# A change to a kernel

A Trainium2 kernel in raw Bass. Each change is traced through the code before it is run; then its result is given, and at the end why.

## The kernel

This version passes the check below. Parts that the changes do not touch are left out, as marked.

~~~python
from contextlib import ExitStack
import concourse.bass as bass
import numpy as np
from concourse import mybir
F32 = mybir.dt.float32
BF16 = mybir.dt.bfloat16
FP16 = mybir.dt.float16
I32 = mybir.dt.int32
ALU = mybir.AluOpType
ACT = mybir.ActivationFunctionType
AX_X = mybir.AxisListType.X
P = 128
EPS = 1e-5
def gnn_kernel(nc, x, src, dst, etype, eweight, w0, b0, gamma, beta, w1, wcomp, b1, out, x1_dram):
    N, D = x.shape
    E = src.shape[0]
    K = w1.shape[0]
    R = wcomp.shape[0]
    assert D == P
    TILES = -(-E // P)
    UNIT = 32
    TILES = -(-TILES // UNIT) * UNIT
    HB = -(-N // P)
    NTAIL = N - (HB - 1) * P
    NPAD = HB * P
    WIN = 12
    LAST_BASE = NPAD - WIN
    PASSES = -(-N // WIN) + 1
    KEYS = HB * WIN
    BATCH = 16
    NB = TILES // BATCH
    BW = BATCH * WIN
    TG = -(-TILES // P)
    TLAST = TILES - (TG - 1) * P
    FULL_ROWS = E // P - (TG - 1) * P
    REST = E % P
    HALF = 8
    RING = 2 * HALF
    GROUPS = P // R
    GT = TILES // GROUPS
    CT = 13
    CHUNKS = GT // CT
    assert GT % CT == 0 and CT * GROUPS * K <= 512 and TLAST == 32 and 0 < REST
    with ExitStack() as ctx:
        def sb(name, shape, dt):
            return ctx.enter_context(nc.sbuf_tensor(name, shape, dt))
        def ps(name, shape, dt=F32):
            return ctx.enter_context(nc.psum_tensor(name, shape, dt))
        def sem(name):
            return ctx.enter_context(nc.semaphore(name))
        ident = sb("ident", [P, P], F32)
        ones = sb("ones", [P, P], F32)
        iota_row = sb("iota_row", [P, P], FP16)
        iota_keys = sb("iota_keys", [P, KEYS], FP16)
        iota_blk = sb("iota_blk", [P, HB], F32)
        iota_win = sb("iota_win", [P, WIN], F32)
        win_ends = sb("win_ends", [1, PASSES], F32)
        part_id = sb("part_id", [P, 1], I32)
        rel_id = sb("rel_id", [P, 1], F32)
        X = sb("X", [P, HB, D], F32)
# ... lines 61 to 66 left out
        wblk = sb("wblk", [P, GROUPS, K], F32)
        ew_t = sb("ew_t", [P, TG, P], F32)
        base_t = sb("base_t", [P, TG], F32)
        max_t = sb("max_t", [P, TG], F32)
        rel = sb("rel", [P, TILES], F32)
        relw = sb("relw", [P, TILES], F32)
        ew = sb("ew", [P, TILES], F32)
        src_i = sb("src_i", [P, TILES], I32)
        ohw = sb("ohw", [P, TILES, WIN], BF16)
        zeros = sb("zeros", [P, P], BF16)
        base_row0 = sb("base_row0", [1, TG * P], F32)
        coef = sb("coef", [P, TILES, K], F32)
        base_row = sb("base_row", [1, TG * P], F32)
        span_row = sb("span_row", [1, TG * P], F32)
        base_i = sb("base_i", [1, TG * P], I32)
        span_max = sb("span_max", [1, 1], F32)
        npass_f = sb("npass_f", [1, 1], F32)
        npass_i = sb("npass_i", [1, 1], I32)
        dinv = sb("dinv", [P, HB], F32)
        Xs = sb("Xs", [P, HB, D], F32)
        OHS = 2 * BATCH
        stage0 = sb("stage0", [P, 2, 2, BATCH], F32)
        sums_all = sb("sums", [P, K * NPAD], F32)
        sums = sums_all[:, :].rearrange("p (k n) -> p k n", k=K)
        sum0 = sums_all[:, 0:NPAD]
        def inside(at, dt, *dims, space=sums_all, size=K * NPAD):
            words = -(-int(np.prod(dims)) * (4 if dt in (F32, I32) else 2) // 4)
            assert at + words <= size
            names = "abcd"[:len(dims)]
            view = space[:, at:at + words].bitcast(dt).rearrange(
                f"p ({' '.join(names)}) -> p {' '.join(names)}", **dict(zip(names, dims)))
            return view, at + words
        at = NPAD
        Xp = []
        for _ in range(3):
            part, at = inside(at, BF16, HB, D)
            Xp.append(part)
        counts, at = inside(at, BF16, 2, HB, BW)
        types, at = inside(at, I32, CT * P)
        oh_type, at = inside(at, F32, CT * P)
        dst_ti, at = inside(at, I32, TG, P)
        src_ti, at = inside(at, I32, TG, P)
        dst_t, at = inside(at, F32, TG, P)
        src_t, at = inside(at, F32, TG, P)
        rel_t, at = inside(at, F32, TG, P)
        hist_at = at
        oh_src, at = inside(at, BF16, OHS, P)
        oh_key, at = inside(at, BF16, OHS, KEYS)
        hist_lo, at = inside(hist_at, BF16, 16, P)
        oh_blk, at = inside(at, BF16, TILES, HB)
        idx = sb("idx", [P, 2, HALF], I32)
        ring_words = RING * D + RING * K * WIN
        rings = sb("rings", [P, ring_words], F32)
        G, at = inside(0, F32, RING, D, space=rings, size=ring_words)
        S, at = inside(at, F32, RING, K, WIN, space=rings, size=ring_words)
        keylo, at = inside(0, F32, 2, TILES, space=rings, size=ring_words)
        src_hi, at = inside(at, F32, TILES, space=rings, size=ring_words)
        valid, at = inside(at, F32, TILES, space=rings, size=ring_words)
        int_a, at = inside(at, I32, TILES, space=rings, size=ring_words)
        dst_lo, at = inside(at, F32, TILES, space=rings, size=ring_words)
        dst_hi, at = inside(at, F32, TILES, space=rings, size=ring_words)
        stats = sb("stats", [P, HB, 6], F32)
        mv = sb("mv", [P, HB, 2], F32)
        rstd = sb("rstd", [P, HB], F32)
# ... lines 131 to 133 left out
        Y = sb("Y", [P, HB, D], F32)
        ring_ps = [ps(f"ring_ps{i}", [P, 512]) for i in range(4)]
        z_ps = [ps(f"z_ps{i}", [P, 512]) for i in range(2)]
        misc = [ps(f"misc{i}", [P, 512]) for i in range(2)]
        s_iota = sem("s_iota")
        s_const = sem("s_const")
        s_pad = sem("s_pad")
        s_ldst = sem("s_ldst")
        s_lsrc = sem("s_lsrc")
        s_lew = sem("s_lew")
        s_lx = sem("s_lx")
        s_lw = sem("s_lw")
        s_types = sem("s_types")
        s_dve = sem("s_dve")
        s_tr = sem("s_tr")
        s_tab = sem("s_tab")
        s_prep = sem("s_prep")
        s_hist = sem("s_hist")
        s_histmm = sem("s_histmm")
        s_oht = sem("s_oht")
        s_cmm = sem("s_cmm")
        s_cev = sem("s_cev")
# ... lines 156 to 160 left out
        s_key = sem("s_key")
# ... lines 162 to 164 left out
        s_cnt = sem("s_cnt")
        s_z = sem("s_z")
        s_zadd = sem("s_zadd")
        s_zself = sem("s_zself")
        s_turn = sem("s_turn")
        s_y = sem("s_y")
        s_yev = sem("s_yev")
# ... lines 172 to 182 left out
        s_out = sem("s_out")
        s_ohw = sem("s_ohw")
        s_zero = sem("s_zero")
        def passes(eng):
            eng.wait_ge(s_prep, 1)
            return eng.value_load(npass_i[0:1, 0:1], min_val=1, max_val=PASSES)
        def block_rows(h):
            return P if h < HB - 1 else NTAIL
        def edges_by_tile(a):
            full = (TG - 1) * P * P
            return (a[0:full].rearrange("(g t p) -> t g p", t=P, p=P),
                    a[full:full + FULL_ROWS * P].rearrange("(t p) -> t p", p=P),
                    a[full + FULL_ROWS * P:E].rearrange("(t p) -> t p", t=1))
        block = ctx.enter_context(nc.Block())
        @block.sync
        def _(sp):
            def load_edges(tile, a, signal):
                main, rows, rest = edges_by_tile(a)
                sp.dma_start(tile[:, 0:TG - 1, :], main).then_inc(signal, 16)
                sp.dma_start(tile[0:FULL_ROWS, TG - 1, :], rows).then_inc(signal, 16)
                sp.dma_start(tile[FULL_ROWS:FULL_ROWS + 1, TG - 1, 0:REST], rest).then_inc(signal, 16)
            sp.wait_ge(s_pad, 1)
            load_edges(dst_ti, dst, s_ldst)
            load_edges(src_ti, src, s_lsrc)
            load_edges(ew_t, eweight.rearrange("e o -> (e o)"), s_lew)
            for c in range(CHUNKS):
                if c == 0:
                    sp.wait_ge(s_pad, 2)
                else:
                    sp.wait_ge(s_oht, c)
                for g in range(GROUPS):
                    e0 = (g * GT + c * CT) * P
                    n = min(CT * P, E - e0)
                    sp.dma_start(types[g * R:(g + 1) * R, 0:n],
                                 etype[e0:e0 + n].partition_broadcast(R)).then_inc(s_types, 16)
            sp.wait_ge(s_x1, 1)
            sp.dma_start(x1_dram[0:(HB - 1) * P, :].rearrange("(h p) f -> p h f", p=P),
                         Xs[:, 0:HB - 1, :]).then_inc(s_x1st, 16)
            sp.dma_start(x1_dram[(HB - 1) * P:N, :], Xs[0:NTAIL, HB - 1, :]).then_inc(s_x1st, 16)
            for h in range(HB):
                sp.wait_ge(s_outr, h + 1)
                n = block_rows(h)
                sp.dma_start(out[h * P:h * P + n, :], Y[0:n, h, :]).then_inc(s_out, 16)
            sp.wait_ge(s_out, 16 * HB)
        @block.gpsimd
        def _(pool):
            g = nc.gpsimd
            g.memset(dst_ti[:, TG - 1, :], -1)
            g.memset(src_ti[:, TG - 1, :], 0)
            g.memset(ew_t[:, TG - 1, :], 0.0).then_inc(s_pad, 1)
            g.memset(types[:, :], 0).then_inc(s_pad, 1)
            g.memset(X[:, HB - 1, :], 0.0)
            g.memset(wblk[:, :, :], 0.0).then_inc(s_pad, 1)
            g.memset(ones[:, :], 1.0)
            g.memset(zeros[:, :], 0.0)
            g.memset(ident[:, :], 0.0).then_inc(s_iota, 1)
            pool.wait_ge(s_iota, 1)
            g.affine_select(out=ident[:, :], in_=ident[:, :], compare_op=ALU.not_equal, fill=1.0, base=0,
                            pattern=[[-1, P]], channel_multiplier=1)
            g.memset(eps_c[:, :], EPS)
            imprecise = dict(allow_small_or_imprecise_dtypes=True)
            g.iota(iota_row[:, :], [[1, P]], base=0, channel_multiplier=0, **imprecise)
            g.iota(iota_keys[:, :], [[1, KEYS]], base=1, channel_multiplier=0, **imprecise)
            g.iota(iota_blk[:, :], [[1, HB]], base=0, channel_multiplier=0, **imprecise)
            g.iota(iota_win[:, :], [[1, WIN]], base=0, channel_multiplier=0, **imprecise)
            g.iota(win_ends[:, :], [[WIN, PASSES]], base=WIN, channel_multiplier=0, **imprecise)
            g.iota(part_id[:, :], [[0, 1]], base=0, channel_multiplier=1).then_inc(s_const, 1)
            n_pass = passes(pool)
            with pool.Fori(0, n_pass) as w:
                pool.wait_ge(s_key, w + 1)
                pool.sem_inc(s_turn)
                with pool.Fori(0, NB // 2) as i:
                    for b in range(2):
                        m = w * NB + i * 2 + b
                        pool.wait_ge(s_oh, (m + 1) * BATCH)
                        g.tensor_copy(stage0[:, b, :, :],
                                      keylo[:, :, bass.ds((i * 2 + b) * BATCH, BATCH)]).then_inc(s_stage0, 1)
            pool.wait_ge(s_zself, n_pass * TILES + 1)
            pool.sem_inc(s_turn)
            g.memset(sums_all[:, NPAD:], 0.0)
            pool.wait_ge(s_y, HB)
            g.memset(sum0, 0.0).then_inc(s_zero, 1)
            pool.wait_ge(s_x1st, 32)
            with pool.Fori(0, n_pass) as w:
                with pool.Fori(0, TILES // RING) as i:
                    for b in range(2):
                        pool.wait_ge(s_stage1, w * (TILES // HALF) + i * 2 + b + 1)
                        pool.sem_inc(s_turn)
                        for j in range(HALF):
                            q = b * HALF + j
                            g.indirect_dma_start(G[:, q, :], None, x1_dram[:, :],
                                                 bass.IndirectOffsetOnAxis(ap=idx[:, b, j:j + 1], axis=0)
                                                 ).then_inc(s_g[q], 16)
        @block.scalar
        def _(act):
# ... lines 278 to 285 left out
            act.dma_start(X[0:NTAIL, HB - 1, :], x[(HB - 1) * P:N, :]).then_inc(s_lx, 16)
            for g in range(GROUPS):
                act.dma_start(wblk[g * R:(g + 1) * R, g, :], wcomp).then_inc(s_lw, 16)
            act.wait_ge(s_histmm, TILES + 16)
            a.activation(dinv[:, :], misc[1][:, 0:HB], ACT.Sqrt, bias=ones[:, 0:1]).then_inc(s_deg, 1)
            act.wait_ge(s_xs, 1)
            a.copy(Xp[0][:, :, :], Xs[:, :, :]).then_inc(s_act, 1)
# ... lines 293 to 296 left out
                act.wait_ge(s_xT, q + 1)
                a.copy(sum0[:, 4 * q * P:(4 * q + n) * P], z_ps[q % 2][:, 0:n * P]).then_inc(s_xTc, 1)
            act.sem_inc(s_cnt, 4)
            n_pass = passes(act)
            with act.Fori(0, n_pass) as w:
                with act.Fori(0, NB // 2) as i:
                    for b in range(2):
# ... lines 304 to 331 left out
        def _(pe):
# ... lines 333 to 338 left out
                                    start=True, stop=True)
            last.then_inc(s_tr, 1)
            pe.wait_ge(s_lew, 48)
            for k, by_tile in enumerate((rel_t, src_t, dst_t, ew_t)):
                for g in range(TG):
                    n = P if g < TG - 1 else TLAST
                    last = t.transpose(ring_ps[k][:, g * P:g * P + n], by_tile[0:n, g, :], ident[0:n, 0:n])
                last.then_inc(s_tr, 1)
            pe.wait_ge(s_tab, 2)
            t.matmul(misc[1][:, 0:HB], zeros[:, :], zeros[:, 0:HB], start=True, stop=False,
                     skip_group_check=True)
            pe.sem_inc(s_histmm, 16)
            with pe.Fori(0, TILES // 16) as i:
                for j in range(16):
                    pe.wait_ge(s_hist, i * 16 + (16 + j + 1))
                    t.matmul(misc[1][:, 0:HB], hist_lo[:, j, :], oh_blk[:, bass.ds(i * 16 + j, 1), :],
                             start=False, stop=False, skip_group_check=True).then_inc(s_histmm, 1)
            pe.wait_ge(s_lw, 16 * (6 + GROUPS))
            for c in range(CHUNKS):
                pe.wait_ge(s_oht, c + 1)
                if c >= 1:
                    pe.wait_ge(s_cev, c)
                for j in range(CT):
                    last = t.matmul(misc[0][:, j * GROUPS * K:(j + 1) * GROUPS * K],
                                    oh_type[:, j * P:(j + 1) * P], wblk[:, :, :].rearrange("p g k -> p (g k)"),
                                    start=True, stop=True)
                last.then_inc(s_cmm, 1)
            pe.wait_ge(s_xs, 1)
# ... lines 367 to 376 left out
            def count(m, b, js=range(BATCH)):
                for j in js:
                    pe.wait_ge(s_oh, m * BATCH + (OHS + j + 1))
                    pe.wait_ge(s_cnt, m * BATCH + (j + 1))
                    t.matmul(ring_ps[j % 4][:, 0:KEYS], oh_src[:, b * BATCH + j, :],
                             oh_key[:, b * BATCH + j, :], start=True, stop=True).then_inc(s_cnt_mm, 1)
            def aggregate(m, b):
                pe.wait_ge(s_cnt, m * BATCH + (4 + BATCH))
                pe.wait_ge(s_zadd, m + 1)
                for h in range(HB):
                    for k in range(3):
                        last = t.matmul(z_ps[b][:, 0:BW], Xp[k][:, h, :], counts[:, b, h, :],
                                        start=(h == 0 and k == 0), stop=(h == HB - 1 and k == 2))
                last.then_inc(s_z, 1)
            n_pass = passes(pe)
            pe.wait_ge(s_act, 2)
            pe.wait_ge(s_xs, 3)
            with pe.Fori(0, n_pass) as w:
# ... lines 395 to 402 left out
                count(m + 1, 1)
                aggregate(m, 0)
                aggregate(m + 1, 1)
            pe.wait_ge(s_zself, n_pass * TILES + 1)
            for h in range(HB):
                if h >= 4:
                    pe.wait_ge(s_yev, h - 3)
# ... lines 410 to 440 left out
        @block.vector
        def _(dve):
            v = nc.vector
            chain = [0]
            def done(ins):
                chain[0] += 1
                ins.then_inc(s_dve, 1)
                dve.wait_ge(s_dve, chain[0])
            dve.wait_ge(s_const, 1)
            done(v.tensor_scalar(part_id[:, :], part_id[:, :], R - 1, None, ALU.bitwise_and))
            v.tensor_copy(rel_id[:, :], part_id[:, :])
            dve.wait_ge(s_ldst, 48)
            done(v.tensor_copy(dst_t[:, :, :], dst_ti[:, :, :]))
            done(v.tensor_scalar(rel_t[:, :, :], dst_t[:, :, :], 0.0, 8192.0, ALU.is_lt, ALU.mult))
# ... lines 455 to 470 left out
            done(v.tensor_reduce(npass_f[:, :], win_ends[:, :], AX_X, ALU.add))
            done(v.tensor_scalar(npass_f[:, :], npass_f[:, :], 1.0, None, ALU.add))
            v.tensor_copy(npass_i[:, :], npass_f[:, :]).then_inc(s_prep, 1)
            dve.wait_ge(s_tr, 4)
            cols = slice(0, TILES)
            v.tensor_copy(relw[:, :], ring_ps[0][:, cols])
            v.tensor_copy(rel[:, :], ring_ps[0][:, cols])
            v.tensor_copy(src_i[:, :], ring_ps[1][:, cols])
            done(v.tensor_copy(int_a[:, :], ring_ps[2][:, cols]))
            done(v.tensor_scalar(src_hi[:, :].bitcast(I32), int_a[:, :], 7, 31, ALU.logical_shift_right, ALU.bitwise_and))
            done(v.tensor_copy(dst_hi[:, :], src_hi[:, :].bitcast(I32)))
            done(v.tensor_scalar(int_a[:, :], int_a[:, :], 127, None, ALU.bitwise_and))
            done(v.tensor_copy(dst_lo[:, :], int_a[:, :]))
            done(v.tensor_scalar(int_a[:, :], src_i[:, :], 127, None, ALU.bitwise_and))
            done(v.tensor_copy(keylo[:, 1, :], int_a[:, :]))
            done(v.tensor_scalar(int_a[:, :], src_i[:, :], 7, None, ALU.logical_shift_right))
            done(v.tensor_copy(src_hi[:, :], int_a[:, :]))
            dve.wait_ge(s_tr, 5)
            done(v.tensor_copy(ew[:, :], ring_ps[3][:, cols]))
            done(v.tensor_tensor(oh_blk[:, :, :], iota_blk[:, :].unsqueeze(1).to_broadcast([P, TILES, HB]),
                                 dst_hi[:, :].unsqueeze(2).to_broadcast([P, TILES, HB]), ALU.is_equal)
                 )
            dve.sem_inc(s_tab, 1)
            dve.sem_inc(s_hist, 16)
            with dve.Fori(0, TILES // 16) as i:
                for j in range(16):
                    if j == 0:
                        dve.wait_ge(s_histmm, i * 16 + 16)
                    v.tensor_scalar(hist_lo[:, j, :], iota_row[:, :], dst_lo[:, bass.ds(i * 16 + j, 1)], None,
                                    ALU.is_equal).then_inc(s_hist, 1)
            for c in range(CHUNKS):
                dve.wait_ge(s_types, 16 * GROUPS * (c + 1))
                if c >= 1:
                    dve.wait_ge(s_cmm, c)
                v.tensor_scalar(oh_type[:, :], types[:, :], rel_id[:, :], None, ALU.is_equal).then_inc(s_oht, 1)
                dve.wait_ge(s_cmm, c + 1)
                for g in range(GROUPS):
                    t0 = g * GT + c * CT
                    last = v.tensor_tensor(
                        coef[:, t0:t0 + CT, :],
                        misc[0][:, 0:CT * GROUPS * K].rearrange("p (j g k) -> p j g k", g=GROUPS, k=K)[:, :, g, :],
                        ew[:, t0:t0 + CT].unsqueeze(2).to_broadcast([P, CT, K]), ALU.mult)
                last.then_inc(s_cev, 1)
            dve.wait_ge(s_deg, 1)
            done(v.reciprocal(dinv[:, :], dinv[:, :]))
            dve.wait_ge(s_lx, 32)
# ... lines 517 to 519 left out
            v.tensor_tensor(Y[:, :, :], Xs[:, :, :], Xp[0][:, :, :], ALU.subtract).then_inc(s_xs, 1)
            dve.wait_ge(s_act, 2)
            v.tensor_tensor(Xp[2][:, :, :], Y[:, :, :], Xp[1][:, :, :], ALU.subtract).then_inc(s_xs, 1)
            n_pass = passes(dve)
            def next_windows():
                v.tensor_scalar(relw[:, :], relw[:, :], float(-WIN), None, ALU.add).then_inc(s_ohw, 1)
                v.tensor_scalar(base_row[:, :], base_row[:, :], float(WIN), float(LAST_BASE),
                                ALU.add, ALU.min).then_inc(s_ohw, 1)
            def first_windows():
                done(v.tensor_copy(relw[:, :], rel[:, :]))
                done(v.tensor_copy(base_row[:, :], base_row0[:, :]))
            def one_hots(m, b):
                dve.wait_ge(s_stage0, m + 1)
                dve.wait_ge(s_cnt_mm, (m + 1) * BATCH)
                for j in range(BATCH):
                    q = b * BATCH + j
                    v.tensor_scalar(oh_src[:, q, :], iota_row[:, :], stage0[:, b, 1, j:j + 1], None, ALU.is_equal)
                    v.tensor_scalar(oh_key[:, q, :], iota_keys[:, :], stage0[:, b, 0, j:j + 1], None,
                                    ALU.is_equal).then_inc(s_oh, 1)
            def add_batch(w, i, b):
                m = w * NB + i * 2 + b
                for j in range(BATCH):
                    tile = (i * 2 + b) * BATCH + j
                    at = v.value_load(base_i[0:1, bass.ds(tile, 1)], min_val=0, max_val=LAST_BASE)
                    if j == 0:
                        dve.wait_ge(s_z, m + 3)
                    dve.wait_ge(s_zself, w * TILES + tile + 1)
                    ins = v.tensor_tensor(sum0[:, bass.ds(at, WIN)], sum0[:, bass.ds(at, WIN)],
                                          z_ps[b][:, j * WIN:(j + 1) * WIN], ALU.add)
                    ins.then_inc(s_zself, 1)
                dve.wait_ge(s_zself, w * TILES + (tile + 2))
                dve.sem_inc(s_zadd, 1)
            dve.sem_inc(s_zadd, 2)
            dve.sem_inc(s_zself, 1)
            dve.sem_inc(s_oh, OHS)
            dve.wait_ge(s_xTc, -(-HB // 4))
            with dve.Fori(0, n_pass) as w:
                v.tensor_scalar(valid[:, :], relw[:, :], 0.0, None, ALU.is_ge).then_inc(s_ohw, 1)
                v.scalar_tensor_tensor(keylo[:, 0, :], src_hi[:, :], float(WIN), relw[:, :], ALU.mult,
                                       ALU.add).then_inc(s_ohw, 1)
                dve.wait_ge(s_ohw, w * 6 + 2)
                v.scalar_tensor_tensor(valid[:, :], relw[:, :], float(WIN - 1), valid[:, :], ALU.is_le,
                                       ALU.mult).then_inc(s_ohw, 1)
                dve.wait_ge(s_ohw, w * 6 + 3)
                v.scalar_tensor_tensor(keylo[:, 0, :], keylo[:, 0, :], 1.0, valid[:, :], ALU.add,
                                       ALU.mult).then_inc(s_key, 1)
                one_hots(w * NB, 0)
# ... lines 567 to 572 left out
                add_batch(w, NB // 2 - 1, 0)
                add_batch(w, NB // 2 - 1, 1)
                next_windows()
                dve.wait_ge(s_ohw, w * 6 + 5)
                v.tensor_copy(base_i[:, :], base_row[:, :]).then_inc(s_ohw, 1)
                dve.wait_ge(s_ohw, w * 6 + 6)
                dve.sem_inc(s_turn)
            dve.wait_ge(s_lw, 16 * (6 + GROUPS))
            for h in range(HB):
                dve.wait_ge(s_y, h + 1)
# ... lines 583 to 606 left out
                                       ALU.subtract, ALU.mult)
            last.then_inc(s_x1, 1)
            dve.wait_ge(s_zero, 1)
            first_windows()
            done(v.tensor_copy(base_i[:, :], base_row[:, :]))
            dve.sem_inc(s_add, 4)
            with dve.Fori(0, n_pass) as w:
                v.tensor_tensor(ohw[:, :, :], relw[:, :].unsqueeze(2).to_broadcast([P, TILES, WIN]),
                                iota_win[:, :].unsqueeze(1).to_broadcast([P, TILES, WIN]),
                                ALU.is_equal).then_inc(s_tab, 1)
                dve.wait_ge(s_tab, w + 3)
                dve.sem_inc(s_turn)
                with dve.Fori(0, TILES // RING) as i:
                    for b in range(2):
# ... lines 621 to 626 left out
                            ALU.mult).then_inc(s_S, 1)
                    for j in range(RING):
                        tile = i * RING + j
                        at = v.value_load(base_i[0:1, bass.ds(tile, 1)], min_val=0, max_val=LAST_BASE)
                        dve.wait_ge(s_mm, w * TILES + tile + (RING + 1))
                        dve.wait_ge(s_add, w * TILES + tile + 4)
                        v.tensor_tensor(sums[:, :, bass.ds(at, WIN)], sums[:, :, bass.ds(at, WIN)],
                                        ring_ps[j % 4][:, 0:K * WIN].rearrange("p (k j) -> p k j", j=WIN),
                                        ALU.add).then_inc(s_add, 1)
                dve.wait_ge(s_add, (w + 1) * TILES + 4)
                v.tensor_scalar(relw[:, :], relw[:, :], float(-WIN), None, ALU.add).then_inc(s_key, 1)
                v.tensor_scalar(base_row[:, :], base_row[:, :], float(WIN), float(LAST_BASE),
                                ALU.add, ALU.min).then_inc(s_key, 1)
                dve.wait_ge(s_key, n_pass + w * 3 + 2)
                v.tensor_copy(base_i[:, :], base_row[:, :]).then_inc(s_key, 1)
                dve.wait_ge(s_key, n_pass + w * 3 + 3)
                dve.sem_inc(s_turn)
            for h in range(HB):
                dve.wait_ge(s_y, HB + 2 + h + 1)
                ins = v.tensor_tensor(Y[:, h, :], ring_ps[h % 4][:, 0:D], b1_all[:, :], ALU.add)
# ... lines 647 to 656 left out
_INS = ['x', 'src', 'dst', 'edge_type_32', 'edge_weight1', 'L0_gnn_W', 'L0_gnn_b', 'L0_gnn_gamma',
        'L0_gnn_beta', 'L1_gnn_weight', 'L1_gnn_w_comp', 'L1_gnn_bias_param']
_OUTS = [((3125, 128), 'float32')]
def kernel(**inputs):
# ... lines 661 to 666 left out
    for name in _INS:
        a = _np.ascontiguousarray(inputs[name])
        arrays[f"in_{name}_dram"] = a
        args.append(nc.dram_tensor(f"in_{name}_dram", a.shape, _mybir.dt.from_np(a.dtype), kind="ExternalInput").ap())
    for i, (shape, dtype) in enumerate(_OUTS):
        dt = _mybir.dt.from_np(_np.dtype(dtype))
        args.append(nc.dram_tensor(f"out_{i}_dram", shape, dt, kind="ExternalOutput").ap())
    args.append(nc.dram_tensor("x1_dram", _OUTS[0][0], _mybir.dt.float32, kind="Internal").ap())
# ... lines 675 to 679 left out
~~~

## The check

Each version is built for the chip and then run in the instruction-level simulator with its race detector on. The run must end, and the outputs must be finite and agree with the reference within bounds. A version can fail by a data race, a semaphore race, a deadlock, NaN or inf, wrong values, a read of memory that it has not written, or a refusal by the build. The simulator fills memory that was never written with NaN and refuses most reads of bytes that still belong to an earlier tile.

## Change 1, to the kernel above

~~~diff
--- before.py
+++ after.py
@@ -38,9 +38,11 @@
     RING = 2 * HALF
     GROUPS = P // R
     GT = TILES // GROUPS
-    CT = 13
+    CT = 8
     CHUNKS = GT // CT
-    assert GT % CT == 0 and CT * GROUPS * K <= 512 and TLAST == 32 and 0 < REST
+    CW = CT * GROUPS * K
+    TYPE_SLOTS = 3
+    assert GT % CT == 0 and CW <= 512 and TLAST == 32 and 0 < REST
     with ExitStack() as ctx:
         def sb(name, shape, dt):
             return ctx.enter_context(nc.sbuf_tensor(name, shape, dt))
@@ -83,7 +85,8 @@
         npass_f = sb("npass_f", [1, 1], F32)
         npass_i = sb("npass_i", [1, 1], I32)
         dinv = sb("dinv", [P, HB], F32)
-        Xs = sb("Xs", [P, HB, D], F32)
+        Xs_all = sb("Xs", [P, HB * D], F32)
+        Xs = Xs_all[:, :].rearrange("p (h f) -> p h f", h=HB)
         OHS = 2 * BATCH
         stage0 = sb("stage0", [P, 2, 2, BATCH], F32)
         sums_all = sb("sums", [P, K * NPAD], F32)
@@ -102,18 +105,21 @@
             part, at = inside(at, BF16, HB, D)
             Xp.append(part)
         counts, at = inside(at, BF16, 2, HB, BW)
-        types, at = inside(at, I32, CT * P)
-        oh_type, at = inside(at, F32, CT * P)
-        dst_ti, at = inside(at, I32, TG, P)
-        src_ti, at = inside(at, I32, TG, P)
-        dst_t, at = inside(at, F32, TG, P)
-        src_t, at = inside(at, F32, TG, P)
-        rel_t, at = inside(at, F32, TG, P)
+        types, at = inside(at, I32, TYPE_SLOTS, CT * P)
+        oh_type, at = inside(at, F32, 2, CT * P)
         hist_at = at
         oh_src, at = inside(at, BF16, OHS, P)
         oh_key, at = inside(at, BF16, OHS, KEYS)
-        hist_lo, at = inside(hist_at, BF16, 16, P)
-        oh_blk, at = inside(at, BF16, TILES, HB)
+        HS = 16
+        ITEMS = TG * WIN
+        hist_lo, at = inside(hist_at, BF16, HS, P)
+        hist_blk, at = inside(at, BF16, ITEMS, HB)
+        is_node, at = inside(at, BF16, 2, WIN, P)
+        dst_ti, at = inside(0, I32, TG, P, space=Xs_all, size=HB * D)
+        src_ti, at = inside(at, I32, TG, P, space=Xs_all, size=HB * D)
+        dst_t, at = inside(at, F32, TG, P, space=Xs_all, size=HB * D)
+        src_t, at = inside(at, F32, TG, P, space=Xs_all, size=HB * D)
+        rel_t, at = inside(at, F32, TG, P, space=Xs_all, size=HB * D)
         idx = sb("idx", [P, 2, HALF], I32)
         ring_words = RING * D + RING * K * WIN
         rings = sb("rings", [P, ring_words], F32)
@@ -123,8 +129,11 @@
         src_hi, at = inside(at, F32, TILES, space=rings, size=ring_words)
         valid, at = inside(at, F32, TILES, space=rings, size=ring_words)
         int_a, at = inside(at, I32, TILES, space=rings, size=ring_words)
-        dst_lo, at = inside(at, F32, TILES, space=rings, size=ring_words)
-        dst_hi, at = inside(at, F32, TILES, space=rings, size=ring_words)
+        node_cnt, at = inside(at, F32, ITEMS, space=rings, size=ring_words)
+        node_i, at = inside(at, I32, ITEMS, space=rings, size=ring_words)
+        node_bits, at = inside(at, I32, ITEMS, space=rings, size=ring_words)
+        node_lo, at = inside(at, F32, ITEMS, space=rings, size=ring_words)
+        node_hi, at = inside(at, F32, ITEMS, space=rings, size=ring_words)
         stats = sb("stats", [P, HB, 6], F32)
         mv = sb("mv", [P, HB, 2], F32)
         rstd = sb("rstd", [P, HB], F32)
@@ -135,6 +144,7 @@
         ring_ps = [ps(f"ring_ps{i}", [P, 512]) for i in range(4)]
         z_ps = [ps(f"z_ps{i}", [P, 512]) for i in range(2)]
         misc = [ps(f"misc{i}", [P, 512]) for i in range(2)]
+        coef_ps = [misc[0], ring_ps[3]]
         s_iota = sem("s_iota")
         s_const = sem("s_const")
         s_pad = sem("s_pad")
@@ -143,8 +153,9 @@
         s_lew = sem("s_lew")
         s_lx = sem("s_lx")
         s_lw = sem("s_lw")
-        s_types = sem("s_types")
+        s_types = [sem(f"s_types{i}") for i in range(TYPE_SLOTS)]
         s_dve = sem("s_dve")
+        s_loop = sem("s_loop")
         s_tr = sem("s_tr")
         s_tab = sem("s_tab")
         s_prep = sem("s_prep")
@@ -165,7 +176,6 @@
         s_cnt = sem("s_cnt")
         s_z = sem("s_z")
         s_zadd = sem("s_zadd")
-        s_zself = sem("s_zself")
         s_turn = sem("s_turn")
         s_y = sem("s_y")
         s_yev = sem("s_yev")
@@ -183,6 +193,7 @@
         s_out = sem("s_out")
         s_ohw = sem("s_ohw")
         s_zero = sem("s_zero")
+        s_relid = sem("s_relid")
         def passes(eng):
             eng.wait_ge(s_prep, 1)
             return eng.value_load(npass_i[0:1, 0:1], min_val=1, max_val=PASSES)
@@ -205,16 +216,15 @@
             load_edges(dst_ti, dst, s_ldst)
             load_edges(src_ti, src, s_lsrc)
             load_edges(ew_t, eweight.rearrange("e o -> (e o)"), s_lew)
+            sp.wait_ge(s_pad, 2)
             for c in range(CHUNKS):
-                if c == 0:
-                    sp.wait_ge(s_pad, 2)
-                else:
-                    sp.wait_ge(s_oht, c)
+                if c >= TYPE_SLOTS:
+                    sp.wait_ge(s_oht, c - TYPE_SLOTS + 1)
                 for g in range(GROUPS):
                     e0 = (g * GT + c * CT) * P
                     n = min(CT * P, E - e0)
-                    sp.dma_start(types[g * R:(g + 1) * R, 0:n],
-                                 etype[e0:e0 + n].partition_broadcast(R)).then_inc(s_types, 16)
+                    sp.dma_start(types[g * R:(g + 1) * R, c % TYPE_SLOTS, 0:n],
+                                 etype[e0:e0 + n].partition_broadcast(R)).then_inc(s_types[c % TYPE_SLOTS], 16)
             sp.wait_ge(s_x1, 1)
             sp.dma_start(x1_dram[0:(HB - 1) * P, :].rearrange("(h p) f -> p h f", p=P),
                          Xs[:, 0:HB - 1, :]).then_inc(s_x1st, 16)
@@ -230,7 +240,7 @@
             g.memset(dst_ti[:, TG - 1, :], -1)
             g.memset(src_ti[:, TG - 1, :], 0)
             g.memset(ew_t[:, TG - 1, :], 0.0).then_inc(s_pad, 1)
-            g.memset(types[:, :], 0).then_inc(s_pad, 1)
+            g.memset(types[:, :, :], 0).then_inc(s_pad, 1)
             g.memset(X[:, HB - 1, :], 0.0)
             g.memset(wblk[:, :, :], 0.0).then_inc(s_pad, 1)
             g.memset(ones[:, :], 1.0)
@@ -247,6 +257,13 @@
             g.iota(iota_win[:, :], [[1, WIN]], base=0, channel_multiplier=0, **imprecise)
             g.iota(win_ends[:, :], [[WIN, PASSES]], base=WIN, channel_multiplier=0, **imprecise)
             g.iota(part_id[:, :], [[0, 1]], base=0, channel_multiplier=1).then_inc(s_const, 1)
+            pool.wait_ge(s_relid, 1)
+            for c in range(CHUNKS):
+                pool.wait_ge(s_types[c % TYPE_SLOTS], 16 * GROUPS * (c // TYPE_SLOTS + 1))
+                if c >= 2:
+                    pool.wait_ge(s_cmm, c - 1)
+                g.tensor_scalar(oh_type[:, c % 2, :], types[:, c % TYPE_SLOTS, :], rel_id[:, :], None,
+                                ALU.is_equal).then_inc(s_oht, 1)
             n_pass = passes(pool)
             with pool.Fori(0, n_pass) as w:
                 pool.wait_ge(s_key, w + 1)
@@ -257,7 +274,7 @@
                         pool.wait_ge(s_oh, (m + 1) * BATCH)
                         g.tensor_copy(stage0[:, b, :, :],
                                       keylo[:, :, bass.ds((i * 2 + b) * BATCH, BATCH)]).then_inc(s_stage0, 1)
-            pool.wait_ge(s_zself, n_pass * TILES + 1)
+            pool.wait_ge(s_zadd, n_pass * NB + 2)
             pool.sem_inc(s_turn)
             g.memset(sums_all[:, NPAD:], 0.0)
             pool.wait_ge(s_y, HB)
@@ -286,7 +303,8 @@
             act.dma_start(X[0:NTAIL, HB - 1, :], x[(HB - 1) * P:N, :]).then_inc(s_lx, 16)
             for g in range(GROUPS):
                 act.dma_start(wblk[g * R:(g + 1) * R, g, :], wcomp).then_inc(s_lw, 16)
-            act.wait_ge(s_histmm, TILES + 16)
+            n_pass = passes(act)
+            act.wait_ge(s_histmm, n_pass * ITEMS + HS)
             a.activation(dinv[:, :], misc[1][:, 0:HB], ACT.Sqrt, bias=ones[:, 0:1]).then_inc(s_deg, 1)
             act.wait_ge(s_xs, 1)
             a.copy(Xp[0][:, :, :], Xs[:, :, :]).then_inc(s_act, 1)
@@ -297,7 +315,6 @@
                 act.wait_ge(s_xT, q + 1)
                 a.copy(sum0[:, 4 * q * P:(4 * q + n) * P], z_ps[q % 2][:, 0:n * P]).then_inc(s_xTc, 1)
             act.sem_inc(s_cnt, 4)
-            n_pass = passes(act)
             with act.Fori(0, n_pass) as w:
                 with act.Fori(0, NB // 2) as i:
                     for b in range(2):
@@ -339,28 +356,28 @@
                                     start=True, stop=True)
             last.then_inc(s_tr, 1)
             pe.wait_ge(s_lew, 48)
-            for k, by_tile in enumerate((rel_t, src_t, dst_t, ew_t)):
+            for k, by_tile in enumerate((rel_t, src_t, ew_t)):
                 for g in range(TG):
                     n = P if g < TG - 1 else TLAST
                     last = t.transpose(ring_ps[k][:, g * P:g * P + n], by_tile[0:n, g, :], ident[0:n, 0:n])
                 last.then_inc(s_tr, 1)
-            pe.wait_ge(s_tab, 2)
+            n_pass = passes(pe)
             t.matmul(misc[1][:, 0:HB], zeros[:, :], zeros[:, 0:HB], start=True, stop=False,
                      skip_group_check=True)
-            pe.sem_inc(s_histmm, 16)
-            with pe.Fori(0, TILES // 16) as i:
-                for j in range(16):
-                    pe.wait_ge(s_hist, i * 16 + (16 + j + 1))
-                    t.matmul(misc[1][:, 0:HB], hist_lo[:, j, :], oh_blk[:, bass.ds(i * 16 + j, 1), :],
+            pe.sem_inc(s_histmm, HS)
+            with pe.Fori(0, n_pass) as w:
+                for q in range(ITEMS):
+                    pe.wait_ge(s_hist, w * ITEMS + (q + 1))
+                    t.matmul(misc[1][:, 0:HB], hist_lo[:, q % HS, :], hist_blk[:, q, :],
                              start=False, stop=False, skip_group_check=True).then_inc(s_histmm, 1)
             pe.wait_ge(s_lw, 16 * (6 + GROUPS))
             for c in range(CHUNKS):
                 pe.wait_ge(s_oht, c + 1)
-                if c >= 1:
-                    pe.wait_ge(s_cev, c)
+                if c >= 2:
+                    pe.wait_ge(s_cev, c - 1)
                 for j in range(CT):
-                    last = t.matmul(misc[0][:, j * GROUPS * K:(j + 1) * GROUPS * K],
-                                    oh_type[:, j * P:(j + 1) * P], wblk[:, :, :].rearrange("p g k -> p (g k)"),
+                    last = t.matmul(coef_ps[c % 2][:, j * GROUPS * K:(j + 1) * GROUPS * K],
+                                    oh_type[:, c % 2, j * P:(j + 1) * P], wblk[:, :, :].rearrange("p g k -> p (g k)"),
                                     start=True, stop=True)
                 last.then_inc(s_cmm, 1)
             pe.wait_ge(s_xs, 1)
@@ -388,7 +405,7 @@
                         last = t.matmul(z_ps[b][:, 0:BW], Xp[k][:, h, :], counts[:, b, h, :],
                                         start=(h == 0 and k == 0), stop=(h == HB - 1 and k == 2))
                 last.then_inc(s_z, 1)
-            n_pass = passes(pe)
+            pe.wait_ge(s_cev, CHUNKS)
             pe.wait_ge(s_act, 2)
             pe.wait_ge(s_xs, 3)
             with pe.Fori(0, n_pass) as w:
@@ -403,7 +420,7 @@
                 count(m + 1, 1)
                 aggregate(m, 0)
                 aggregate(m + 1, 1)
-            pe.wait_ge(s_zself, n_pass * TILES + 1)
+            pe.wait_ge(s_zadd, n_pass * NB + 2)
             for h in range(HB):
                 if h >= 4:
                     pe.wait_ge(s_yev, h - 3)
@@ -441,14 +458,22 @@
         @block.vector
         def _(dve):
             v = nc.vector
-            chain = [0]
-            def done(ins):
-                chain[0] += 1
-                ins.then_inc(s_dve, 1)
-                dve.wait_ge(s_dve, chain[0])
+            class Chain:
+                def __init__(self, signal):
+                    self.signal, self.n = signal, 0
+                def restart(self):
+                    dve.sem_inc(s_turn)
+                    dve.sem_clear(self.signal)
+                    self.n = 0
+                def done(self, ins):
+                    self.n += 1
+                    ins.then_inc(self.signal, 1)
+                    dve.wait_ge(self.signal, self.n)
+            done = Chain(s_dve).done
+            loop = Chain(s_loop)
             dve.wait_ge(s_const, 1)
             done(v.tensor_scalar(part_id[:, :], part_id[:, :], R - 1, None, ALU.bitwise_and))
-            v.tensor_copy(rel_id[:, :], part_id[:, :])
+            v.tensor_copy(rel_id[:, :], part_id[:, :]).then_inc(s_relid, 1)
             dve.wait_ge(s_ldst, 48)
             done(v.tensor_copy(dst_t[:, :, :], dst_ti[:, :, :]))
             done(v.tensor_scalar(rel_t[:, :, :], dst_t[:, :, :], 0.0, 8192.0, ALU.is_lt, ALU.mult))
@@ -471,46 +496,52 @@
             done(v.tensor_reduce(npass_f[:, :], win_ends[:, :], AX_X, ALU.add))
             done(v.tensor_scalar(npass_f[:, :], npass_f[:, :], 1.0, None, ALU.add))
             v.tensor_copy(npass_i[:, :], npass_f[:, :]).then_inc(s_prep, 1)
-            dve.wait_ge(s_tr, 4)
+            n_pass = passes(dve)
+            dve.wait_ge(s_tr, 2)
+            item = [P, TG, WIN]
+            with dve.Fori(0, n_pass) as w:
+                loop.restart()
+                for g in range(TG):
+                    eq = is_node[:, g % 2, :, :]
+                    loop.done(v.tensor_tensor(eq, rel_t[:, g, :].unsqueeze(1).to_broadcast([P, WIN, P]),
+                                              iota_win[:, :].unsqueeze(2).to_broadcast([P, WIN, P]), ALU.is_equal))
+                    last = v.tensor_reduce(node_cnt[:, g * WIN:(g + 1) * WIN], eq, AX_X, ALU.add)
+                loop.done(last)
+                loop.done(v.tensor_tensor(node_i[:, :].rearrange("p (g j) -> p g j", g=TG),
+                                          base_t[:, :].unsqueeze(2).to_broadcast(item),
+                                          iota_win[:, :].unsqueeze(1).to_broadcast(item), ALU.add))
+                loop.done(v.tensor_scalar(node_bits[:, :], node_i[:, :], 127, None, ALU.bitwise_and))
+                loop.done(v.tensor_copy(node_lo[:, :], node_bits[:, :]))
+                loop.done(v.tensor_scalar(node_bits[:, :], node_i[:, :], 7, None, ALU.logical_shift_right))
+                loop.done(v.tensor_copy(node_hi[:, :], node_bits[:, :]))
+                dve.wait_ge(s_histmm, w * ITEMS + HS)
+                loop.done(v.tensor_tensor(hist_blk[:, :, :], node_hi[:, :].unsqueeze(2).to_broadcast([P, ITEMS, HB]),
+                                          iota_blk[:, :].unsqueeze(1).to_broadcast([P, ITEMS, HB]), ALU.is_equal))
+                for q in range(ITEMS):
+                    if q % HS == 0 and q:
+                        dve.wait_ge(s_histmm, w * ITEMS + (q + HS))
+                    v.tensor_scalar(hist_lo[:, q % HS, :], iota_row[:, :], node_lo[:, q:q + 1],
+                                    node_cnt[:, q:q + 1], ALU.is_equal, ALU.mult).then_inc(s_hist, 1)
+                v.tensor_scalar(rel_t[:, :, :], rel_t[:, :, :], float(-WIN), None, ALU.add)
+                loop.done(v.tensor_scalar(base_t[:, :], base_t[:, :], float(WIN), float(LAST_BASE), ALU.add, ALU.min))
+            dve.wait_ge(s_tr, 3)
             cols = slice(0, TILES)
             v.tensor_copy(relw[:, :], ring_ps[0][:, cols])
             v.tensor_copy(rel[:, :], ring_ps[0][:, cols])
-            v.tensor_copy(src_i[:, :], ring_ps[1][:, cols])
-            done(v.tensor_copy(int_a[:, :], ring_ps[2][:, cols]))
-            done(v.tensor_scalar(src_hi[:, :].bitcast(I32), int_a[:, :], 7, 31, ALU.logical_shift_right, ALU.bitwise_and))
-            done(v.tensor_copy(dst_hi[:, :], src_hi[:, :].bitcast(I32)))
-            done(v.tensor_scalar(int_a[:, :], int_a[:, :], 127, None, ALU.bitwise_and))
-            done(v.tensor_copy(dst_lo[:, :], int_a[:, :]))
+            done(v.tensor_copy(src_i[:, :], ring_ps[1][:, cols]))
             done(v.tensor_scalar(int_a[:, :], src_i[:, :], 127, None, ALU.bitwise_and))
             done(v.tensor_copy(keylo[:, 1, :], int_a[:, :]))
             done(v.tensor_scalar(int_a[:, :], src_i[:, :], 7, None, ALU.logical_shift_right))
             done(v.tensor_copy(src_hi[:, :], int_a[:, :]))
-            dve.wait_ge(s_tr, 5)
-            done(v.tensor_copy(ew[:, :], ring_ps[3][:, cols]))
-            done(v.tensor_tensor(oh_blk[:, :, :], iota_blk[:, :].unsqueeze(1).to_broadcast([P, TILES, HB]),
-                                 dst_hi[:, :].unsqueeze(2).to_broadcast([P, TILES, HB]), ALU.is_equal)
-                 )
-            dve.sem_inc(s_tab, 1)
-            dve.sem_inc(s_hist, 16)
-            with dve.Fori(0, TILES // 16) as i:
-                for j in range(16):
-                    if j == 0:
-                        dve.wait_ge(s_histmm, i * 16 + 16)
-                    v.tensor_scalar(hist_lo[:, j, :], iota_row[:, :], dst_lo[:, bass.ds(i * 16 + j, 1)], None,
-                                    ALU.is_equal).then_inc(s_hist, 1)
+            dve.wait_ge(s_tr, 4)
+            done(v.tensor_copy(ew[:, :], ring_ps[2][:, cols]))
             for c in range(CHUNKS):
-                dve.wait_ge(s_types, 16 * GROUPS * (c + 1))
-                if c >= 1:
-                    dve.wait_ge(s_cmm, c)
-                v.tensor_scalar(oh_type[:, :], types[:, :], rel_id[:, :], None, ALU.is_equal).then_inc(s_oht, 1)
                 dve.wait_ge(s_cmm, c + 1)
-                for g in range(GROUPS):
-                    t0 = g * GT + c * CT
-                    last = v.tensor_tensor(
-                        coef[:, t0:t0 + CT, :],
-                        misc[0][:, 0:CT * GROUPS * K].rearrange("p (j g k) -> p j g k", g=GROUPS, k=K)[:, :, g, :],
-                        ew[:, t0:t0 + CT].unsqueeze(2).to_broadcast([P, CT, K]), ALU.mult)
-                last.then_inc(s_cev, 1)
+                part = slice(c * CT, (c + 1) * CT)
+                v.tensor_tensor(coef[:, :, :].rearrange("p (g t) k -> p g t k", g=GROUPS)[:, :, part, :],
+                                coef_ps[c % 2][:, 0:CW].rearrange("p (t g k) -> p g t k", g=GROUPS, k=K),
+                                ew[:, :].rearrange("p (g t) -> p g t", g=GROUPS)[:, :, part].unsqueeze(3)
+                                .to_broadcast([P, GROUPS, CT, K]), ALU.mult).then_inc(s_cev, 1)
             dve.wait_ge(s_deg, 1)
             done(v.reciprocal(dinv[:, :], dinv[:, :]))
             dve.wait_ge(s_lx, 32)
@@ -520,14 +551,15 @@
             v.tensor_tensor(Y[:, :, :], Xs[:, :, :], Xp[0][:, :, :], ALU.subtract).then_inc(s_xs, 1)
             dve.wait_ge(s_act, 2)
             v.tensor_tensor(Xp[2][:, :, :], Y[:, :, :], Xp[1][:, :, :], ALU.subtract).then_inc(s_xs, 1)
-            n_pass = passes(dve)
             def next_windows():
-                v.tensor_scalar(relw[:, :], relw[:, :], float(-WIN), None, ALU.add).then_inc(s_ohw, 1)
-                v.tensor_scalar(base_row[:, :], base_row[:, :], float(WIN), float(LAST_BASE),
-                                ALU.add, ALU.min).then_inc(s_ohw, 1)
-            def first_windows():
-                done(v.tensor_copy(relw[:, :], rel[:, :]))
-                done(v.tensor_copy(base_row[:, :], base_row0[:, :]))
+                v.tensor_scalar(relw[:, :], relw[:, :], float(-WIN), None, ALU.add)
+                loop.done(v.tensor_scalar(base_row[:, :], base_row[:, :], float(WIN), float(LAST_BASE),
+                                          ALU.add, ALU.min))
+                loop.done(v.tensor_copy(base_i[:, :], base_row[:, :]))
+            def starts(tile, n):
+                return nc.values_load_multi_w_load_instructions(
+                    base_i[0:1, bass.ds(tile, n)], engines=[mybir.EngineType.DVE], min_val=0, max_val=LAST_BASE,
+                    skip_runtime_bounds_check_because="clamped to 0..LAST_BASE when made")[1]
             def one_hots(m, b):
                 dve.wait_ge(s_stage0, m + 1)
                 dve.wait_ge(s_cnt_mm, (m + 1) * BATCH)
@@ -538,29 +570,28 @@
                                     ALU.is_equal).then_inc(s_oh, 1)
             def add_batch(w, i, b):
                 m = w * NB + i * 2 + b
+                at = []
+                for j0 in range(0, BATCH, HALF):
+                    at += starts((i * 2 + b) * BATCH + j0, HALF)
+                dve.wait_ge(s_zadd, m + 2)
+                loop.restart()
+                dve.wait_ge(s_z, m + 3)
                 for j in range(BATCH):
-                    tile = (i * 2 + b) * BATCH + j
-                    at = v.value_load(base_i[0:1, bass.ds(tile, 1)], min_val=0, max_val=LAST_BASE)
-                    if j == 0:
-                        dve.wait_ge(s_z, m + 3)
-                    dve.wait_ge(s_zself, w * TILES + tile + 1)
-                    ins = v.tensor_tensor(sum0[:, bass.ds(at, WIN)], sum0[:, bass.ds(at, WIN)],
+                    ins = v.tensor_tensor(sum0[:, bass.ds(at[j], WIN)], sum0[:, bass.ds(at[j], WIN)],
                                           z_ps[b][:, j * WIN:(j + 1) * WIN], ALU.add)
-                    ins.then_inc(s_zself, 1)
-                dve.wait_ge(s_zself, w * TILES + (tile + 2))
-                dve.sem_inc(s_zadd, 1)
+                    if j < BATCH - 1:
+                        loop.done(ins)
+                    else:
+                        ins.then_inc(s_zadd, 1)
             dve.sem_inc(s_zadd, 2)
-            dve.sem_inc(s_zself, 1)
             dve.sem_inc(s_oh, OHS)
             dve.wait_ge(s_xTc, -(-HB // 4))
             with dve.Fori(0, n_pass) as w:
-                v.tensor_scalar(valid[:, :], relw[:, :], 0.0, None, ALU.is_ge).then_inc(s_ohw, 1)
-                v.scalar_tensor_tensor(keylo[:, 0, :], src_hi[:, :], float(WIN), relw[:, :], ALU.mult,
-                                       ALU.add).then_inc(s_ohw, 1)
-                dve.wait_ge(s_ohw, w * 6 + 2)
-                v.scalar_tensor_tensor(valid[:, :], relw[:, :], float(WIN - 1), valid[:, :], ALU.is_le,
-                                       ALU.mult).then_inc(s_ohw, 1)
-                dve.wait_ge(s_ohw, w * 6 + 3)
+                loop.restart()
+                loop.done(v.tensor_scalar(valid[:, :], relw[:, :], 0.0, None, ALU.is_ge))
+                v.scalar_tensor_tensor(keylo[:, 0, :], src_hi[:, :], float(WIN), relw[:, :], ALU.mult, ALU.add)
+                loop.done(v.scalar_tensor_tensor(valid[:, :], relw[:, :], float(WIN - 1), valid[:, :], ALU.is_le,
+                                                 ALU.mult))
                 v.scalar_tensor_tensor(keylo[:, 0, :], keylo[:, 0, :], 1.0, valid[:, :], ALU.add,
                                        ALU.mult).then_inc(s_key, 1)
                 one_hots(w * NB, 0)
@@ -573,10 +604,7 @@
                 add_batch(w, NB // 2 - 1, 0)
                 add_batch(w, NB // 2 - 1, 1)
                 next_windows()
-                dve.wait_ge(s_ohw, w * 6 + 5)
-                v.tensor_copy(base_i[:, :], base_row[:, :]).then_inc(s_ohw, 1)
-                dve.wait_ge(s_ohw, w * 6 + 6)
-                dve.sem_inc(s_turn)
+            dve.wait_ge(s_zadd, n_pass * NB + 2)
             dve.wait_ge(s_lw, 16 * (6 + GROUPS))
             for h in range(HB):
                 dve.wait_ge(s_y, h + 1)
@@ -607,14 +635,15 @@
                                        ALU.subtract, ALU.mult)
             last.then_inc(s_x1, 1)
             dve.wait_ge(s_zero, 1)
-            first_windows()
-            done(v.tensor_copy(base_i[:, :], base_row[:, :]))
+            v.tensor_copy(relw[:, :], rel[:, :])
+            v.tensor_copy(base_row[:, :], base_row0[:, :])
+            done(v.tensor_copy(base_i[:, :], base_row0[:, :]))
             dve.sem_inc(s_add, 4)
             with dve.Fori(0, n_pass) as w:
                 v.tensor_tensor(ohw[:, :, :], relw[:, :].unsqueeze(2).to_broadcast([P, TILES, WIN]),
                                 iota_win[:, :].unsqueeze(1).to_broadcast([P, TILES, WIN]),
-                                ALU.is_equal).then_inc(s_tab, 1)
-                dve.wait_ge(s_tab, w + 3)
+                                ALU.is_equal).then_inc(s_ohw, 1)
+                dve.wait_ge(s_ohw, w + 1)
                 dve.sem_inc(s_turn)
                 with dve.Fori(0, TILES // RING) as i:
                     for b in range(2):
@@ -627,20 +656,17 @@
                             ALU.mult).then_inc(s_S, 1)
                     for j in range(RING):
                         tile = i * RING + j
-                        at = v.value_load(base_i[0:1, bass.ds(tile, 1)], min_val=0, max_val=LAST_BASE)
+                        if j % HALF == 0:
+                            half_starts = starts(tile, HALF)
+                        at = half_starts[j % HALF]
                         dve.wait_ge(s_mm, w * TILES + tile + (RING + 1))
                         dve.wait_ge(s_add, w * TILES + tile + 4)
                         v.tensor_tensor(sums[:, :, bass.ds(at, WIN)], sums[:, :, bass.ds(at, WIN)],
                                         ring_ps[j % 4][:, 0:K * WIN].rearrange("p (k j) -> p k j", j=WIN),
                                         ALU.add).then_inc(s_add, 1)
                 dve.wait_ge(s_add, (w + 1) * TILES + 4)
-                v.tensor_scalar(relw[:, :], relw[:, :], float(-WIN), None, ALU.add).then_inc(s_key, 1)
-                v.tensor_scalar(base_row[:, :], base_row[:, :], float(WIN), float(LAST_BASE),
-                                ALU.add, ALU.min).then_inc(s_key, 1)
-                dve.wait_ge(s_key, n_pass + w * 3 + 2)
-                v.tensor_copy(base_i[:, :], base_row[:, :]).then_inc(s_key, 1)
-                dve.wait_ge(s_key, n_pass + w * 3 + 3)
-                dve.sem_inc(s_turn)
+                loop.restart()
+                next_windows()
             for h in range(HB):
                 dve.wait_ge(s_y, HB + 2 + h + 1)
                 ins = v.tensor_tensor(Y[:, h, :], ring_ps[h % 4][:, 0:D], b1_all[:, :], ALU.add)
~~~

### Trace

1. Hunks in order.
- Constants: CT 13 to 8, plus CW and TYPE_SLOTS=3.
- `Xs` becomes a view of `Xs_all`.
- `types` gets 3 slots and `oh_type` 2. The five edge arrays move into `Xs_all`; `hist_blk`, `is_node` and `node_*` are new; `oh_blk`, `dst_lo` and `dst_hi` go.
- `coef_ps` = misc[0], ring_ps[3].
- Semaphores: three `s_types`, `s_loop`, `s_relid`; `s_zself` goes.
- SP: type loads by slot.
- Pool: now builds `oh_type`, and waits on `s_zadd`.
- ACT: pass count read early.
- PE: three transposes, windowed histogram, two coefficient banks.
- DVE: `Chain`, histogram loop, one coefficient product per chunk, `starts`, `add_batch`, `next_windows`, layer-2 waits.

2. Sizes. N=3125 gives HB=25, NPAD=3200, LAST_BASE=3188. R=32 gives GROUPS=4. TLAST==32 with GT divisible by 13 fits TILES=416, TG=4, GT=104, so CHUNKS=13. K=8 fits the old layout: it ended at word 25536 of 25600. CW=256. New layout: 12800+3072+2048=17920 is `hist_at`; `oh_key` ends at 24768 and `is_node` at 21080. `Xs_all` uses 2560 of 3200 words, and `rings` 2320 of 3584. All fit.

3. Last type load: does `n = min(CT*P, E-e0)` stay positive? The old last chunk needed E > 403·128=51584. The new one starts at 408·128=52224. The tile count allows E up to 53248, but E is not printed. N=3125 with 17 edges per node is 53125, giving n=901. Some doubt remains for E in 51585..52224. Columns past n hold the slot's earlier types; they are finite and are multiplied by the zero padding of `ew_t`.

4. Type slots. Chunk 0 waits s_types[0]≥64, chunk 3 waits ≥128, chunk 12 waits ≥320. SP issues chunk 3 after `s_oht`≥1, so chunk 0 was consumed and its 64 had all arrived. No later increment can fill an earlier count. The memset precedes through `s_pad`≥2.

5. One-hot slots. Pool at c=2 waits `s_cmm`≥1 and at c=12 waits ≥11, so matmuls of chunk c-2 are finished. PE waits `s_oht`≥c+1 and `s_cev`≥c-1. DVE reads bank c%2 while PE writes the other. `rel_id` is signalled by `s_relid`. Pool touches only SBUF here, so its lack of PSUM access does not matter.

6. ring_ps[3] is later written by `count`. The added `pe.wait_ge(s_cev, CHUNKS)` covers the last DVE read of it. ring_ps[0..2] were read on DVE before the coefficient products, so that wait also covers them.

7. Transposes. Lines 333-338 are partly left out; the printed `last.then_inc(s_tr, 1)` gives 1, then rel 2, src 3, ew 4. DVE waits 2 before changing `rel_t` and `base_t`, 3 before ring_ps[0] and [1], 4 before ring_ps[2]. The sources match the new order.

8. Histogram handshake, ITEMS=48. PE adds 16 to `s_histmm`. DVE at w=0 waits 16, and at q=16 waits 32, so sixteen matmuls are done before slot 0 is rewritten. At q=32 it waits 48. At w=1 it waits 64, so all of pass 0 is done before `hist_blk` is rewritten. PE waits `s_hist` ≥ 48w+q+1; the initial +16 on `s_hist` disappeared on both sides. ACT waits 48·n_pass+16. The counts agree.

9. Is the zero matmul safe without `s_tab`≥2? `passes(pe)` waits `s_prep`, which follows DVE's wait on `s_const`; Pool wrote `zeros` earlier in its FIFO. DVE's printed reductions for npass also precede `s_prep`. The other `s_tab` increment is unprinted.

10. Histogram values. Equal entries in `rel_t` count node base+j. A padded edge starts from dst -1, below its base, outside real windows. When base clamps at 3188, the unclamped window would exceed every real node, so its counts are zero. Node high and low bits select block and row. Counts up to 128 and ones are exact in bf16, and the PSUM sum is fp32.

11. DVE hazards inside that loop. `is_node` is waited for before the reduction. Buffer 0 is rewritten at g=2 after g=1's wait, which comes behind g=0's reduction in the FIFO. The four reductions end in `loop.done(last)`. The `rel_t` shift has no wait of its own, but the later `base_t` operation completes behind it and is waited for. The Trainium skill warns that DRAIN alone does not make a same-engine read safe; a semaphore stands at each dependent read here.

12. `Xs_all` overlap: `Xs` is written (lines partly left out) after `s_deg` and `s_lx`. By then DVE has seen `s_tr`≥4, so PE has read all transposed arrays, and DVE's own reads are older and already covered by its `done` and `loop.done` waits.

13. `sem_clear(s_loop)`: can a late increment land after the clear? Every `loop.done` is waited on by DVE itself. The sixteenth add signals `s_zadd` instead. `next_windows` after a batch continues from 15 to 16 and 17, then waits. Each looped body begins by restarting, so build-time counts and runtime values agree. No other printed engine waits on it.

14. `add_batch`. Initial `s_zadd`=2. m=0 waits 2, m=1 waits 3, after batch 0's last add; a middle m waits m+2. `aggregate` waits m+1, meaning batch m-2 is evacuated. The final value is 26·n_pass+2, matching the Pool, PE and DVE waits. Fifteen internal adds to `sum0` are each waited for, which handles overlapping windows.

15. `starts` loads eight registers, sixteen held in `add_batch`. `base_i` is written before with a wait and is bounded by LAST_BASE. The register allocator's capacity is not printed; a refusal there is possible but not shown.

16. Coefficient product: all shapes are [P,4,8,8], with one PSUM input. Column (t,g,k) maps to tile g·104+c·8+t, which agrees with the type load's `g * GT + c * CT`.

17. Pass and layer-2 counts. The first `keylo` write is behind the awaited `valid` write. `s_ohw` is used only by layer 2 now, so w+1 is correct. Layer-2 `relw`, `base_row`, `base_i` finish before the next trip through `next_windows`.

18. Deadlock: Pool's type loop needs PE, which needs DVE's histogram. That needs edge loads, `s_tr` and Pool constants already emitted. Inside its type-load loop SP waits only for `s_oht`, and ACT issues its loads before `passes`. No cycle appears.

19. Forecast: no printed fault survives. The riskiest new access is rewriting `hist_lo` and `hist_blk` across passes, closed by `dve.wait_ge(s_histmm, w * ITEMS + HS)` and its in-pass counterpart. Remaining risk lies in register allocation and hidden lines. Passing is expected.

Verdict before the run: it passes the check (chance of passing: 80 in 100).

### Result

The version passed the check.

## Why change 1 passed

A near version failed with a data race:

~~~text
PsumBankConflict: PSUM bank conflict (core 0): DVE READ(misc0) and the earlier PE WRITE(misc0) both use PSUM bank 6, partitions 0-31, and nothing orders them: the earlier instruction is PE instruction #85 and engine DVE is only synchronized with PE instructions through #77.
Prior Instruction I-959 :  PE Matmult out=[dt.float32@misc0_set+480:[[512, 128], [1, 32]]] in=[dt.float32@wblk_set:[[32, 128], [1, 32]], dt.float32@sums_set+17792:[[25600, 128], [1, 128]]] start_tensor_calc=True stop_tensor_calc=True tile_size=(128, 128) tile_position=(0, 0)  update:S[s_cmm]++1
[cut]
~~~

From that version to this one:

~~~diff
--- before.py
+++ after.py
@@ -43,5 +43,5 @@
     CW = CT * GROUPS * K
     TYPE_SLOTS = 3
-    assert GT % CT == 0 and 2 * CW <= 512 and TLAST == 32 and 0 < REST
+    assert GT % CT == 0 and CW <= 512 and TLAST == 32 and 0 < REST
     with ExitStack() as ctx:
         def sb(name, shape, dt):
@@ -145,4 +145,5 @@
         z_ps = [ps(f"z_ps{i}", [P, 512]) for i in range(2)]
         misc = [ps(f"misc{i}", [P, 512]) for i in range(2)]
+        coef_ps = [misc[0], ring_ps[3]]
         s_iota = sem("s_iota")
         s_const = sem("s_const")
@@ -376,6 +377,5 @@
                     pe.wait_ge(s_cev, c - 1)
                 for j in range(CT):
-                    at = (c % 2) * CW + j * GROUPS * K
-                    last = t.matmul(misc[0][:, at:at + GROUPS * K],
+                    last = t.matmul(coef_ps[c % 2][:, j * GROUPS * K:(j + 1) * GROUPS * K],
                                     oh_type[:, c % 2, j * P:(j + 1) * P], wblk[:, :, :].rearrange("p g k -> p (g k)"),
                                     start=True, stop=True)
@@ -406,4 +406,5 @@
                                         start=(h == 0 and k == 0), stop=(h == HB - 1 and k == 2))
                 last.then_inc(s_z, 1)
+            pe.wait_ge(s_cev, CHUNKS)
             pe.wait_ge(s_act, 2)
             pe.wait_ge(s_xs, 3)
@@ -539,5 +540,5 @@
                 part = slice(c * CT, (c + 1) * CT)
                 v.tensor_tensor(coef[:, :, :].rearrange("p (g t) k -> p g t k", g=GROUPS)[:, :, part, :],
-                                misc[0][:, (c % 2) * CW:(c % 2 + 1) * CW].rearrange("p (t g k) -> p g t k", g=GROUPS, k=K),
+                                coef_ps[c % 2][:, 0:CW].rearrange("p (t g k) -> p g t k", g=GROUPS, k=K),
                                 ew[:, :].rearrange("p (g t) -> p g t", g=GROUPS)[:, :, part].unsqueeze(3)
                                 .to_broadcast([P, GROUPS, CT, K]), ALU.mult).then_inc(s_cev, 1)
~~~

The near version broke in the coefficient pipeline. PE may fill chunk c+1 while DVE still reads chunk c, because `if c >= 2: pe.wait_ge(s_cev, c - 1)` only holds PE until chunk c-2 has been read. `coef_ps = [misc[0], ring_ps[3]]` makes this overlap safe by putting neighbouring chunks in different PSUM tensors, each a full bank of 512 fp32.

The near version put both chunks in `misc[0]`, at `(c % 2) * CW`. The message's write starts at column 480 = 256 + 7·32, the last matmul of an odd chunk. The concurrent DVE read is most likely of the even half, columns 0 to 255. DVE is synchronized through PE #77 while the write is #85, eight matmuls later: one chunk of `CT = 8`. The columns are disjoint, yet the bank and partitions 0-31 are shared.

The deciding rule is that two engines must be ordered per PSUM bank and 32-partition quadrant, whatever the addresses. The simulator's message names exactly that pair, bank 6 and partitions 0-31, and the Trainium skill's PSUM page states the rule: the chip raises `PSUM_COLLISION` and colliding reads can return wrong data (near version not run on a chip).

`ring_ps[3]` is reused later by `count`; `pe.wait_ge(s_cev, CHUNKS)` makes PE wait until DVE has read every chunk.

The trace in hindsight. The forecast was right. Step 5 decided it with "DVE reads bank c%2 while PE writes the other", and step 6 closed the later reuse of `ring_ps[3]`. Step 19 ranked the histogram rewrite as riskiest, while the near run failed at the coefficient banks that step 5 had closed. No conclusion is false, but step 13's "Each looped body begins by restarting" is too broad: the layer-2 body restarts only just before `next_windows()`, which is enough because no `loop.done` comes earlier in that body.

The message confirms step 2's layout: slot 1 of `oh_type` begins at 15872 + 1024 = 16896, and 16896 + 896 = 17792 as printed; the row of 25600 agrees with K=8 and NPAD=3200.

Step 15's open doubt about registers is settled, since the version built. Step 3's doubt about the last chunk's length did no harm in this run. Step 12 rested partly on left-out lines, as did step 9's `s_tab` remark and the start of step 7.

To carry over. When a PSUM product is double-buffered so that PE writes one slot while DVE reads the other, check that the slots lie in different banks (or quadrants), not merely in disjoint columns, and that the borrowed bank's next user waits for the last read.
